# A change to a kernel

A Trainium2 kernel in raw Bass for eight cores. Each change is traced through the code before it is run; then its result is given, and at the end why.

## The inputs

From the reference program:

~~~python
kernel_name = 'mk_prb_d1_jaxref_r8_5e906a'
~~~

The reference program's inputs, by name, type and shape, before any split over the cores:

~~~text
L0_attn_x: float32 [2, 1024, 512]
L0_attn_Wq: float32 [512, 16, 32]
L0_attn_bq: float32 [16, 32]
L0_attn_Wk: float32 [512, 16, 8]
L0_attn_bk: float32 [16, 8]
L0_attn_Wv: float32 [512, 16, 8]
L0_attn_bv: float32 [16, 8]
L0_ffn_w1: float32 [1792, 512]
L0_ffn_w1_scale: float32 [14, 4]
L0_ffn_w3: float32 [1792, 512]
L0_ffn_w3_scale: float32 [14, 4]
L0_ffn_w2: float32 [512, 1792]
L0_ffn_w2_scale: float32 [4, 14]
~~~

## The kernel

This version passes the check below.

~~~python
from contextlib import ExitStack
import concourse.bass as bass
from concourse import mybir
F32 = mybir.dt.float32
BF16 = mybir.dt.bfloat16
F32R = mybir.dt.float32r
ALU = mybir.AluOpType
ACT = mybir.ActivationFunctionType
AX = mybir.AxisListType
CORES = 8
P = 128
EPS = 1e-5
WARM_UP, WARM_UP_MORE = 10, 4
GATE, UP, DOWN = 0, 1, 2
def fused_block(nc: bass.Bass, x, scales, biases, wq, wkv_all, first_gate, first_up, gu_all, dn_all, out):
    T, E = x.shape
    NBLK = dn_all.shape[0]
    MATS = 3
    KB = E // P
    TILES = T // P
    DH = wkv_all.shape[3]
    REP = wq.shape[2] // DH
    HKV = 8
    D = DH // HKV
    SCALES = MATS * KB
    BANK = 512
    QKV = 3 * DH
    GU_RING, DN_RING, H_RING = 4, 4, 4
    LAST = NBLK - 1
    BIAS_LO = 32
    BY_MATRIX = 4
    assert TILES == 2 and T <= BANK and DH == P and DH * REP == E == BANK and TILES * 2 * DH <= BANK
    assert NBLK * SCALES <= BANK and NBLK == 14 and biases.shape == (REP, QKV)
    EXP_STEP = 8
    STEADY = 4
    SCALE_AT = {n: [n + 3] for n in range(4, EXP_STEP)} | {n: [n + 2] for n in range(EXP_STEP + 1, NBLK - 2)}
    SPLIT_AT = {n: [n + 2] for n in range(4, NBLK - 2)}
    DN_AT = {n: [n - 1] for n in range(4, NBLK - 3)} | {NBLK - 3: [NBLK - 4, NBLK - 3], NBLK - 2: [NBLK - 2, LAST]}
    DN_SCALED_BY_DVE = [0, 1, EXP_STEP]
    DOWN_AT = {n: [n - 2] for n in range(2, NBLK)}
    LN_STEPS = ["stats0", "moments0", "less_mean0", "stats1", "moments1", "half", "guess", "square", "newton", "rstd"]
    VALUES_READ = 10
    x_tiles = x.rearrange("(t p) e -> t p e", p=P)
    out_tiles = out.rearrange("(t p) e -> t p e", p=P)
    def upto(blocks, n):
        return sum(b <= n for b in blocks)
    def gu_count(n, m):
        return 2 * n + m + 1 if n < BY_MATRIX else BY_MATRIX + n + 1
    def hi_count(n, m):
        return gu_count(n, m) - 1
    with ExitStack() as ctx:
        def sb(name, shape, dt=F32):
            return ctx.enter_context(nc.sbuf_tensor(name, shape, dt))
        def ps(name, shape):
            return ctx.enter_context(nc.psum_tensor(name, shape, F32))
        def sem(name):
            return ctx.enter_context(nc.semaphore(name))
        acc = sb("acc", [P, TILES, E])
        xn = sb("xn", [P, TILES, E])
        xT_hi = sb("xT_hi", [P, KB, T], F32R)
        xT_lo = sb("xT_lo", [P, KB, T], F32R)
        w_raw = sb("w_raw", [P, NBLK, MATS, E])
        gu_hi = sb("gu_hi", [P, GU_RING, 2, E], F32R)
        gu_lo = sb("gu_lo", [P, GU_RING, 2, E], F32R)
        dn_hi = sb("dn_hi", [P, DN_RING, E], F32R)
        dn_lo = sb("dn_lo", [P, DN_RING, E], F32R)
        gate = sb("gate", [P, H_RING, T])
        h_hi = sb("h_hi", [P, H_RING, T], F32R)
        h_lo = sb("h_lo", [P, H_RING, T], F32R)
        wq_raw = sb("wq_raw", [P, KB, DH * REP])
        wq_sum = sb("wq_sum", [P, KB, DH])
        wkv = sb("wkv", [P, KB, 2, DH])
        wqkv_hi = sb("wqkv_hi", [P, KB, 3, DH], F32R)
        wqkv_lo = sb("wqkv_lo", [P, KB, 3, DH], F32R)
        scale_row = sb("scale_row", [P, NBLK * SCALES])
        bias_raw = sb("bias_raw", [BIAS_LO + REP, QKV])
        bias_parts = sb("bias_parts", [BIAS_LO + REP, QKV], F32R)
        scale = sb("scale", [P, NBLK, SCALES])
        warm_up = sb("warm_up", [P, BANK], BF16)
        ident = sb("ident", [P, P])
        ones = sb("ones", [P, P])
        ones_r = sb("ones_r", [BIAS_LO + REP, P], F32R)
        query = sb("query", [P, TILES, DH])
        scores = sb("scores", [P, TILES, D, D])
        top = sb("top", [P, TILES, D])
        total = sb("total", [P, TILES, D])
        att_out = sb("att_out", [P, TILES, DH])
        stats = sb("stats", [P, TILES, 6])
        mean_var = sb("mean_var", [P, TILES, 2])
        less_mean = sb("less_mean", [P, 1])
        half, std, guess, square, newton, rstd = (
            sb(s, [P, TILES]) for s in ("half", "std", "guess", "square", "newton", "rstd"))
        eps = sb("eps", [P, 1])
        warm = sb("warm", [P, 2])
        products = wq_raw[:].rearrange("p kb n -> p (kb n)")
        ps_g = ps("ps_g", [P, 2, BANK])
        ps_u = ps("ps_u", [P, 2, BANK])
        ps_y = ps("ps_y", [P, TILES, BANK])
        ps_kv = ps("ps_kv", [P, TILES, 2 * DH])
        ps_scale = ps("ps_scale", [P, BANK])
        KB_HALVES = (slice(0, KB // 2), slice(KB // 2, KB))
        COL_HALVES = (slice(0, E // 2), slice(E // 2, E))
        x_turned = [b.rearrange("p (kb t) -> p kb t", t=T) for b in (ps_y[:, 0], ps_u[:, 1])]
        scale_ps = ps_scale[:, 0:NBLK * SCALES].rearrange("p (n s) -> p n s", n=NBLK)
        OUT_PIECES = [(0, slice(0, E), ps_y[:, 0]), (1, slice(0, E // 2), ps_kv[:, 0, 0:E // 2]),
                      (1, slice(E // 2, E), ps_scale[:, 0:E // 2])]
        x_in = [sem(f"x_in{t}") for t in range(TILES)]
        gu_in = [sem(f"gu_in{n}") for n in range(NBLK)]
        dn_in = [sem(f"dn_in{n}") for n in range(NBLK)]
        up0_in, scales_in, bias_in, wkv_in, wq_in, stored = (
            sem(s) for s in ("up0_in", "scales_in", "bias_in", "wkv_in", "wq_in", "stored"))
        bias_cleared, warm_up_set, eps_set, ones_set, row_cleared, ident_set, ln_ops, sqrt_done, centred, xn_act_done, xn_dve_done, t_done = (
            sem(s) for s in ("bias_cleared", "warm_up_set", "eps_set", "ones_set", "row_cleared", "ident_set", "ln_ops", "sqrt_done", "centred",
                             "xn_act_done", "xn_dve_done", "t_done"))
        xhi_done, xlo_done, ones_r_set, bias_hi_done, bias_lo_done = (
            sem(s) for s in ("xhi_done", "xlo_done", "ones_r_set", "bias_hi_done", "bias_lo_done"))
        scale_spread, scale_copied = (sem(s) for s in ("scale_spread", "scale_copied"))
        gu_scaled, gate0_hi_done, gu_hi_done, gu_lo_done = (
            sem(s) for s in ("gu_scaled", "gate0_hi_done", "gu_hi_done", "gu_lo_done"))
        dn_scaled_dve, dn_scaled_act, dn_hi_done, dn_lo_done = (
            sem(s) for s in ("dn_scaled_dve", "dn_scaled_act", "dn_hi_done", "dn_lo_done"))
        wkv_hi_done, wkv_lo_done, wq_summed, wq_hi_done, wq_lo_done = (
            sem(s) for s in ("wkv_hi_done", "wkv_lo_done", "wq_summed", "wq_hi_done", "wq_lo_done"))
        g_done, u_done, silu_done, prod_done, hhi_done, hlo_done, y_done, tile_done, most_added, acc_done = (
            sem(s) for s in ("g_done", "u_done", "silu_done", "prod_done", "hhi_done", "hlo_done", "y_done", "tile_done",
                             "most_added", "acc_done"))
        qkv_done, query_moved, kv_moved, att_ops, exp_ready, exp_done = (
            sem(s) for s in ("qkv_done", "query_moved", "kv_moved", "att_ops", "exp_ready", "exp_done"))
        block = ctx.enter_context(nc.Block())
        def by_kb(w):
            return w.rearrange("p (kb n) -> p kb n", kb=KB)
        def scale_operand(scales_of_block, first, count):
            return scales_of_block[:, first:first + count].unsqueeze(2).broadcast_to([P, count, P])
        @block.sync
        def _(sp):
            def load_gate_up(n):
                sp.dma_start(w_raw[:, n, GATE:UP + 1], gu_all[n - 1]).then_inc(gu_in[n], 16)
            def load_down(n):
                sp.dma_start(w_raw[:, n, DOWN], dn_all[n]).then_inc(dn_in[n], 16)
            for t in range(TILES):
                sp.dma_start(acc[:, t], x_tiles[t]).then_inc(x_in[t], 16)
            sp.dma_start(w_raw[:, 0, GATE], first_gate).then_inc(gu_in[0], 16)
            sp.dma_start(w_raw[:, 0, UP], first_up).then_inc(up0_in, 16)
            load_gate_up(1)
            load_gate_up(2)
            load_down(0)
            load_gate_up(3)
            load_down(1)
            sp.dma_start(wkv[:], wkv_all).then_inc(wkv_in, 16)
            sp.dma_start(wq_raw[:], wq).then_inc(wq_in, 16)
            for n in range(4, NBLK):
                load_gate_up(n)
                load_down(n - 2)
            load_down(LAST - 1)
            load_down(LAST)
            for i, (t, cols, _) in enumerate(OUT_PIECES):
                sp.wait_ge(acc_done, i + 1)
                sp.dma_start(out_tiles[t][:, cols], acc[:, t, cols]).then_inc(stored, 16)
            sp.wait_ge(stored, 16 * len(OUT_PIECES))
        @block.tensor
        def _(pe):
            def warm(count):
                for _i in range(count):
                    pe.matmul(ps_g[:, 0, :], warm_up[:, 0:P], warm_up[:], start=True, stop=True)
            def transpose_half(half):
                for t in (1, 0):
                    if t:
                        pe.wait_ge(xn_dve_done, half + 1)
                    else:
                        pe.wait_ge(xn_act_done, half + 1)
                    for i in range(KB // 2):
                        kb = KB_HALVES[half].start + i
                        last = pe.transpose(x_turned[half][:, i, t * P:(t + 1) * P], xn[:, t, kb * P:(kb + 1) * P], ident[:])
                last.then_inc(t_done, 1)
            def spread_scales():
                pe.wait_ge(scales_in, 16)
                pe.wait_ge(ones_set, 1)
                pe.matmul(ps_scale[:, 0:NBLK * SCALES], ones[:], scale_row[:], start=True, stop=True
                          ).then_inc(scale_spread, 1)
            def keys_values_queries_of(t):
                return ps_g[:, 1, 0:QKV] if t else ps_kv[:].rearrange("p t n -> p (t n)")[:, 0:QKV]
            def spread_biases(t):
                pe.matmul(keys_values_queries_of(t), ones_r[:], bias_parts[:], start=True, stop=False)
            def keys_values_queries(t):
                cols = slice(t * P, (t + 1) * P)
                to = keys_values_queries_of(t)
                parts = [(kb, a, w) for a, w in ((xT_hi, wqkv_hi), (xT_lo, wqkv_hi), (xT_hi, wqkv_lo)) for kb in range(KB)]
                for i, (kb, a, w) in enumerate(parts):
                    if i == 0:
                        pe.wait_ge(wkv_hi_done, 1)
                        pe.wait_ge(wq_hi_done, 1)
                    if i == 2 * KB:
                        pe.wait_ge(wkv_lo_done, 1)
                        pe.wait_ge(wq_lo_done, 1)
                    last = pe.matmul(to, a[:, kb, cols], w[:, kb].rearrange("p m n -> p (m n)"), start=False,
                                     stop=(i == len(parts) - 1))
                last.then_inc(qkv_done, 1)
            def first_gate_up():
                for w, xt, m, first, final in ((gu_hi, xT_hi, GATE, True, False), (gu_hi, xT_hi, UP, True, False),
                                               (gu_lo, xT_hi, GATE, False, False), (gu_hi, xT_lo, GATE, False, True),
                                               (gu_hi, xT_lo, UP, False, False), (gu_lo, xT_hi, UP, False, True)):
                    ps_m, done = (ps_g, g_done) if m == GATE else (ps_u, u_done)
                    if first and m == GATE:
                        pe.wait_ge(gate0_hi_done, 1)
                    elif first:
                        pe.wait_ge(bias_lo_done, 1)
                        spread_biases(0)
                        pe.wait_ge(gu_hi_done, hi_count(0, UP))
                    if w is gu_lo:
                        pe.wait_ge(gu_lo_done, gu_count(0, m))
                    if xt is xT_lo and m == GATE:
                        pe.wait_ge(xlo_done, 2)
                    for kb in range(KB):
                        if first and m == GATE:
                            pe.wait_ge(xhi_done, kb // (KB // 2) + 1)
                        last = pe.matmul(ps_m[:, 0, 0:T], w[:, 0, m, kb * P:(kb + 1) * P], xt[:, kb, :],
                                         start=first and kb == 0, stop=final and kb == KB - 1)
                    if final:
                        last.then_inc(done, 1)
            def gate_up(n):
                for m, ps_m, done, freed in ((GATE, ps_g, g_done, silu_done), (UP, ps_u, u_done, hlo_done)):
                    if n >= 2:
                        pe.wait_ge(freed, n - 1)
                    pe.wait_ge(gu_hi_done, hi_count(n, m))
                    parts = [(kb, w, xt) for w, xt in ((gu_hi, xT_hi), (gu_hi, xT_lo), (gu_lo, xT_hi))
                             for kb in range(KB)]
                    for i, (kb, w, xt) in enumerate(parts):
                        if i == 2 * KB:
                            pe.wait_ge(gu_lo_done, gu_count(n, m))
                        last = pe.matmul(ps_m[:, n % 2, 0:T], w[:, n % GU_RING, m, kb * P:(kb + 1) * P], xt[:, kb, :],
                                         start=(i == 0), stop=(i == len(parts) - 1))
                    last.then_inc(done, 1)
            def down_parts(n):
                hi, lo = h_hi[:, n % H_RING], h_lo[:, n % H_RING]
                w_hi, w_lo = dn_hi[:, n % DN_RING], dn_lo[:, n % DN_RING]
                return [(hi, w_hi), (lo, w_hi), (hi, w_lo)]
            def down_tile(n, t, to, cols=slice(0, E), first=False, final=False):
                for i, (h, w) in enumerate(down_parts(n)):
                    if i == 1:
                        pe.wait_ge(hlo_done, n + 1)
                    if i == 2:
                        pe.wait_ge(dn_lo_done, n + 1)
                    last = pe.matmul(to, h[:, t * P:(t + 1) * P], w[:, cols], start=first and i == 0,
                                     stop=final and i == 2)
                return last
            def wait_down(n):
                pe.wait_ge(dn_hi_done, n + 1)
                pe.wait_ge(hhi_done, n + 1)
            def down(n):
                wait_down(n)
                for t in range(TILES):
                    last = down_tile(n, t, ps_y[:, t], first=n == 0, final=n == LAST - 2 and t == 1)
                last.then_inc(y_done, 1)
            def last_downs():
                wait_down(LAST - 1)
                pe.wait_ge(att_ops, VALUES_READ)
                pe.wait_ge(gu_scaled, gu_count(LAST, UP))
                for t, cols, to in OUT_PIECES:
                    down_tile(LAST - 1, t, to, cols, first=t == 1)
                    if t == 0:
                        wait_down(LAST)
                    down_tile(LAST, t, to, cols, final=True).then_inc(tile_done, 1)
            pe.wait_ge(warm_up_set, 1)
            warm(WARM_UP)
            spread_scales()
            warm(WARM_UP_MORE)
            pe.wait_ge(ident_set, 1)
            for half in range(2):
                transpose_half(half)
            first_gate_up()
            for n in range(1, NBLK):
                gate_up(n)
                for earlier in DOWN_AT.get(n, []):
                    down(earlier)
                if n == 3:
                    keys_values_queries(0)
                    pe.wait_ge(silu_done, n + 1)
                    spread_biases(1)
                    keys_values_queries(1)
                if n == 4:
                    pe.wait_ge(kv_moved, 1)
            last_downs()
        @block.scalar
        def _(act):
            def square_roots():
                act.wait_ge(ln_ops, LN_STEPS.index("moments1") + 1)
                nc.scalar.activation(std[:], mean_var[:, :, 1], ACT.Sqrt, bias=eps[:]).then_inc(sqrt_done, 1)
            def centre():
                act.wait_ge(ln_ops, LN_STEPS.index("less_mean0") + 1)
                nc.scalar.activation(xn[:, 0], acc[:, 0], ACT.Identity, bias=less_mean[:]).then_inc(centred, 1)
            def normalize():
                act.wait_ge(centred, 1)
                act.wait_ge(ln_ops, LN_STEPS.index("rstd") + 1)
                for cols in COL_HALVES:
                    nc.scalar.mul(xn[:, 0, cols], xn[:, 0, cols], rstd[:, 0:1]).then_inc(xn_act_done, 1)
            def key_value_weights_hi():
                act.wait_ge(wkv_in, 16)
                nc.scalar.copy(wqkv_hi[:, :, 0:2], wkv[:]).then_inc(wkv_hi_done, 1)
            def query_weights_hi():
                act.wait_ge(wq_summed, 1)
                nc.scalar.copy(wqkv_hi[:, :, 2], wq_sum[:]).then_inc(wq_hi_done, 1)
            def x_hi(half):
                act.wait_ge(t_done, half + 1)
                nc.scalar.copy(xT_hi[:, KB_HALVES[half]], x_turned[half]).then_inc(xhi_done, 1)
            def copy_scales():
                act.wait_ge(scale_spread, 1)
                nc.scalar.copy(scale[:], scale_ps).then_inc(scale_copied, 1)
            def matrix_hi(n, m):
                act.wait_ge(gu_scaled, gu_count(n, m))
                nc.scalar.copy(gu_hi[:, n, m], w_raw[:, n, m]).then_inc(gu_hi_done, 1)
            def gate_up_hi(n):
                act.wait_ge(gu_scaled, gu_count(n, UP))
                if n >= GU_RING:
                    act.wait_ge(u_done, n - GU_RING + 1)
                nc.scalar.copy(gu_hi[:, n % GU_RING], w_raw[:, n, GATE:UP + 1]).then_inc(gu_hi_done, 1)
            def down_scale(n):
                act.wait_ge(dn_in[n], 16)
                for j in range(KB):
                    w = w_raw[:, n, DOWN, j * P:(j + 1) * P]
                    s = DOWN * KB + j
                    last = nc.scalar.mul(w, w, scale[:, n, s:s + 1])
                last.then_inc(dn_scaled_act, 1)
            def down_hi(n):
                if n not in DN_SCALED_BY_DVE:
                    act.wait_ge(dn_scaled_act, n + 1 - upto(DN_SCALED_BY_DVE, n))
                else:
                    act.wait_ge(dn_scaled_dve, upto(DN_SCALED_BY_DVE, n))
                if n >= DN_RING:
                    act.wait_ge(y_done, n - DN_RING + 1)
                nc.scalar.copy(dn_hi[:, n % DN_RING], w_raw[:, n, DOWN]).then_inc(dn_hi_done, 1)
            def move_queries_keys_values():
                act.wait_ge(qkv_done, TILES)
                both = ps_kv[:].rearrange("p t n -> p (t n)")
                nc.scalar.copy(query[:, 0], both[:, 2 * DH:QKV]).then_inc(query_moved, 1)
                nc.scalar.copy(query[:, 1], ps_g[:, 1, 2 * DH:QKV]).then_inc(query_moved, 1)
                act.wait_ge(query_moved, TILES)
                nc.scalar.copy(ps_kv[:, 1], ps_g[:, 1, 0:2 * DH]).then_inc(kv_moved, 1)
            def silu(n):
                act.wait_ge(g_done, n + 1)
                if n >= H_RING:
                    act.wait_ge(prod_done, n - H_RING + 1)
                nc.scalar.activation(gate[:, n % H_RING], ps_g[:, n % 2, 0:T], ACT.Silu).then_inc(silu_done, 1)
            def hidden_hi(n):
                act.wait_ge(prod_done, n + 1)
                if n >= H_RING:
                    act.wait_ge(y_done, n - H_RING + 1)
                nc.scalar.copy(h_hi[:, n % H_RING], ps_u[:, n % 2, 0:T]).then_inc(hhi_done, 1)
            act.wait_ge(row_cleared, 1)
            act.dma_start(scale_row[0:1, :], scales).then_inc(scales_in, 16)
            act.wait_ge(bias_cleared, 1)
            for row in (0, BIAS_LO):
                act.dma_start(bias_raw[row:row + REP], biases).then_inc(bias_in, 16)
            act.wait_ge(eps_set, 1)
            nc.scalar.activation(warm[:, 0:1], eps[:], ACT.Sqrt, bias=eps[:])
            centre()
            square_roots()
            copy_scales()
            normalize()
            x_hi(0)
            x_hi(1)
            matrix_hi(0, UP)
            nc.scalar.activation(warm[:, 1:2], eps[:], ACT.Silu)
            matrix_hi(1, GATE)
            matrix_hi(1, UP)
            silu(0)
            matrix_hi(2, GATE)
            matrix_hi(2, UP)
            hidden_hi(0)
            down_hi(0)
            silu(1)
            matrix_hi(3, GATE)
            matrix_hi(3, UP)
            hidden_hi(1)
            down_hi(1)
            silu(2)
            key_value_weights_hi()
            hidden_hi(2)
            query_weights_hi()
            silu(3)
            gate_up_hi(4)
            down_scale(2)
            down_hi(2)
            gate_up_hi(5)
            move_queries_keys_values()
            for n in range(STEADY, NBLK):
                silu(n)
                hidden_hi(n - 1)
                if n == EXP_STEP:
                    act.wait_ge(exp_ready, 1)
                    nc.scalar.activation(scores[:], scores[:], ACT.Exp, scale=float(D) ** -0.5).then_inc(exp_done, 1)
                for b in DN_AT.get(n, []):
                    if b not in DN_SCALED_BY_DVE:
                        down_scale(b)
                    down_hi(b)
                for later in SPLIT_AT.get(n, []):
                    gate_up_hi(later)
            hidden_hi(LAST)
        @block.gpsimd
        def _(pool):
            def gate_up_lo(n):
                pool.wait_ge(gu_hi_done, hi_count(n, UP))
                nc.gpsimd.tensor_tensor(gu_lo[:, n % GU_RING], w_raw[:, n, GATE:UP + 1],
                                        gu_hi[:, n % GU_RING].bitcast(F32), ALU.subtract).then_inc(gu_lo_done, 1)
            def down_lo(n):
                pool.wait_ge(dn_hi_done, n + 1)
                nc.gpsimd.tensor_tensor(dn_lo[:, n % DN_RING], w_raw[:, n, DOWN], dn_hi[:, n % DN_RING].bitcast(F32),
                                        ALU.subtract).then_inc(dn_lo_done, 1)
            nc.gpsimd.memset(scale_row[:], 0.0).then_inc(row_cleared, 1)
            nc.gpsimd.memset(bias_raw[:], 0.0).then_inc(bias_cleared, 1)
            nc.gpsimd.memset(eps[:], EPS).then_inc(eps_set, 1)
            nc.gpsimd.memset(ones[:], 1.0).then_inc(ones_set, 1)
            pool.wait_ge(ones_set, 1)
            nc.gpsimd.affine_select(ident[:], ones[:], pattern=[[-1, P]], base=0, channel_multiplier=1,
                                    compare_op=ALU.is_equal, fill=0.0).then_inc(ident_set, 1)
            nc.gpsimd.tensor_copy(ones_r[:], ones[0:BIAS_LO + REP, :]).then_inc(ones_r_set, 1)
            pool.wait_ge(ones_r_set, 1)
            pool.wait_ge(bias_in, 2 * 16)
            nc.gpsimd.tensor_copy(bias_parts[:], bias_raw[:]).then_inc(bias_hi_done, 1)
            pool.wait_ge(bias_hi_done, 1)
            low = bias_parts[BIAS_LO:BIAS_LO + REP]
            nc.gpsimd.tensor_tensor(low, bias_raw[BIAS_LO:BIAS_LO + REP], low.bitcast(F32), ALU.subtract
                                    ).then_inc(bias_lo_done, 1)
            pool.wait_ge(bias_lo_done, 1)
            pool.wait_ge(xn_dve_done, 2)
            pool.wait_ge(gate0_hi_done, 1)
            nc.gpsimd.tensor_tensor(gu_lo[:, 0, GATE], w_raw[:, 0, GATE], gu_hi[:, 0, GATE].bitcast(F32), ALU.subtract
                                    ).then_inc(gu_lo_done, 1)
            for n in range(BY_MATRIX):
                for m in (GATE, UP)[n == 0:]:
                    pool.wait_ge(gu_hi_done, hi_count(n, m))
                    nc.gpsimd.tensor_tensor(gu_lo[:, n, m], w_raw[:, n, m], gu_hi[:, n, m].bitcast(F32), ALU.subtract
                                            ).then_inc(gu_lo_done, 1)
                if n >= 2:
                    down_lo(n - 2)
            pool.wait_ge(wkv_hi_done, 1)
            nc.gpsimd.tensor_tensor(wqkv_lo[:, :, 0:2], wkv[:], wqkv_hi[:, :, 0:2].bitcast(F32), ALU.subtract
                                    ).then_inc(wkv_lo_done, 1)
            gate_up_lo(4)
            down_lo(2)
            gate_up_lo(5)
            for n in range(STEADY, NBLK):
                for b in DN_AT.get(n, []):
                    down_lo(b)
                for later in SPLIT_AT.get(n, []):
                    gate_up_lo(later)
        @block.vector
        def _(dve):
            def layernorm():
                def behind(*steps):
                    dve.wait_ge(ln_ops, max(LN_STEPS.index(step) + 1 for step in steps))
                dve.wait_ge(x_in[0], 16)
                nc.vector.bn_stats(stats[:, 0], acc[:, 0]).then_inc(ln_ops, 1)
                behind("stats0")
                nc.vector.bn_aggr(mean_var[:, 0], stats[:, 0]).then_inc(ln_ops, 1)
                behind("moments0")
                nc.vector.tensor_scalar(less_mean[:], mean_var[:, 0, 0:1], -1.0, None, ALU.mult).then_inc(ln_ops, 1)
                dve.wait_ge(x_in[1], 16)
                nc.vector.bn_stats(stats[:, 1], acc[:, 1]).then_inc(ln_ops, 1)
                behind("stats1")
                nc.vector.bn_aggr(mean_var[:, 1], stats[:, 1]).then_inc(ln_ops, 1)
                behind("moments1")
                nc.vector.tensor_scalar(half[:], mean_var[:, :, 1], EPS, -0.5, ALU.add, ALU.mult).then_inc(ln_ops, 1)
                dve.wait_ge(sqrt_done, 1)
                nc.vector.reciprocal(guess[:], std[:]).then_inc(ln_ops, 1)
                behind("guess")
                nc.vector.tensor_tensor(square[:], guess[:], guess[:], ALU.mult).then_inc(ln_ops, 1)
                behind("half", "square")
                nc.vector.tensor_tensor(newton[:], square[:], half[:], ALU.mult).then_inc(ln_ops, 1)
                behind("newton")
                nc.vector.scalar_tensor_tensor(rstd[:], newton[:], 1.5, guess[:], ALU.add, ALU.mult).then_inc(ln_ops, 1)
            def normalize():
                dve.wait_ge(ln_ops, LN_STEPS.index("rstd") + 1)
                for cols in COL_HALVES:
                    nc.vector.tensor_scalar(xn[:, 1, cols], acc[:, 1, cols], mean_var[:, 1, 0:1], rstd[:, 1:2],
                                            ALU.subtract, ALU.mult).then_inc(xn_dve_done, 1)
            def first_gate_hi():
                dve.wait_ge(gu_scaled, 1)
                nc.vector.tensor_copy(gu_hi[:, 0, GATE], w_raw[:, 0, GATE]).then_inc(gate0_hi_done, 1)
            def x_lo(half):
                dve.wait_ge(xhi_done, half + 1)
                kbs = KB_HALVES[half]
                nc.vector.tensor_tensor(xT_lo[:, kbs], x_turned[half], xT_hi[:, kbs].bitcast(F32), ALU.subtract
                                        ).then_inc(xlo_done, 1)
            def scale_matrix(n, m):
                if m == GATE:
                    dve.wait_ge(gu_in[n], 16)
                elif n == 0:
                    dve.wait_ge(up0_in, 16)
                if n == 0 and m == GATE:
                    dve.wait_ge(scale_copied, 1)
                w = by_kb(w_raw[:, n, m])
                nc.vector.tensor_tensor(w, w, scale_operand(scale_ps[:, n], m * KB, KB), ALU.mult
                                        ).then_inc(gu_scaled, 1)
            def scale_gate_up(n):
                dve.wait_ge(gu_in[n], 16)
                w = w_raw[:, n, GATE:UP + 1].rearrange("p m (kb n) -> p (m kb) n", kb=KB)
                nc.vector.tensor_tensor(w, w, scale_operand(scale_ps[:, n], 0, 2 * KB), ALU.mult).then_inc(gu_scaled, 1)
            def scale_down(n):
                dve.wait_ge(dn_in[n], 16)
                w = by_kb(w_raw[:, n, DOWN])
                nc.vector.tensor_tensor(w, w, scale_operand(scale_ps[:, n], DOWN * KB, KB), ALU.mult
                                        ).then_inc(dn_scaled_dve, 1)
            def hidden_product(n):
                dve.wait_ge(silu_done, n + 1)
                dve.wait_ge(u_done, n + 1)
                up = ps_u[:, n % 2, 0:T]
                nc.vector.tensor_tensor(up, gate[:, n % H_RING], up, ALU.mult).then_inc(prod_done, 1)
            def hidden_lo(n):
                dve.wait_ge(hhi_done, n + 1)
                if n >= H_RING:
                    dve.wait_ge(y_done, n - H_RING + 1)
                nc.vector.tensor_tensor(h_lo[:, n % H_RING], ps_u[:, n % 2, 0:T], h_hi[:, n % H_RING].bitcast(F32),
                                        ALU.subtract).then_inc(hlo_done, 1)
            def sum_query_weights():
                dve.wait_ge(wq_in, 16)
                nc.vector.tensor_reduce(wq_sum[:], wq_raw[:].rearrange("p kb (n r) -> p kb n r", r=REP), AX.X,
                                        ALU.add).then_inc(wq_summed, 1)
            def query_weights_lo():
                dve.wait_ge(wq_hi_done, 1)
                nc.vector.tensor_tensor(wqkv_lo[:, :, 2], wq_sum[:], wqkv_hi[:, :, 2].bitcast(F32), ALU.subtract
                                        ).then_inc(wq_lo_done, 1)
            att = [0]
            def att_op(ins):
                att[0] += 1
                ins.then_inc(att_ops, 1)
            def att_wait():
                dve.wait_ge(att_ops, att[0])
            deh = products.rearrange("p (d e h) -> p d e h", d=D, e=D)
            dhe = products.rearrange("p (d h e) -> p d h e", d=D, h=HKV)
            def key_products(t):
                if t == 0:
                    dve.wait_ge(kv_moved, 1)
                else:
                    att_wait()
                q = query[:, t].rearrange("p (d h) -> p d h", d=D)
                k = ps_kv[:, t, 0:DH].rearrange("p (e h) -> p e h", e=D)
                att_op(nc.vector.tensor_tensor(deh, q.unsqueeze(2).broadcast_to([P, D, D, HKV]),
                                               k.unsqueeze(1).broadcast_to([P, D, D, HKV]), ALU.mult))
            def score_sums(t):
                att_wait()
                att_op(nc.vector.tensor_reduce(scores[:, t], deh, AX.X, ALU.add))
            def subtract_top():
                att_wait()
                att_op(nc.vector.tensor_reduce(top[:], scores[:], AX.X, ALU.max))
                att_wait()
                nc.vector.tensor_tensor(scores[:], scores[:], top[:].unsqueeze(3).broadcast_to([P, TILES, D, D]),
                                        ALU.subtract).then_inc(exp_ready, 1)
            def softmax_total():
                dve.wait_ge(exp_done, 1)
                att_op(nc.vector.tensor_reduce(total[:], scores[:], AX.X, ALU.add))
                att_wait()
                att_op(nc.vector.reciprocal(total[:], total[:]))
            def value_products(t):
                att_wait()
                v = ps_kv[:, t, DH:2 * DH].rearrange("p (e h) -> p h e", e=D)
                att_op(nc.vector.tensor_tensor(dhe, scores[:, t].unsqueeze(2).broadcast_to([P, D, HKV, D]),
                                               v.unsqueeze(1).broadcast_to([P, D, HKV, D]), ALU.mult))
            def value_sums(t):
                att_wait()
                att_op(nc.vector.tensor_reduce(att_out[:, t].rearrange("p (d h) -> p d h", d=D), dhe, AX.X, ALU.add))
            def add_attention():
                att_wait()
                o = att_out[:].rearrange("p t (d h) -> p t d h", d=D)
                att_op(nc.vector.tensor_tensor(o, o, total[:].unsqueeze(3).broadcast_to([P, TILES, D, HKV]), ALU.mult))
                att_wait()
                a = acc[:].rearrange("p t (n r) -> p t n r", r=REP)
                att_op(nc.vector.tensor_tensor(a, a, att_out[:].unsqueeze(3).broadcast_to([P, TILES, DH, REP]),
                                               ALU.add))
            after_step = {
                4: [lambda: score_sums(0)],
                5: [lambda: key_products(1)],
                6: [lambda: score_sums(1)],
                7: [subtract_top],
                8: [softmax_total, lambda: value_products(0)],
                9: [lambda: value_sums(0)],
                10: [lambda: value_products(1)],
                11: [lambda: value_sums(1)],
                12: [add_attention],
            }
            nc.vector.memset(warm_up[:], 0.0).then_inc(warm_up_set, 1)
            layernorm()
            normalize()
            scale_matrix(0, GATE)
            first_gate_hi()
            scale_matrix(0, UP)
            x_lo(0)
            x_lo(1)
            for n, m in ((1, GATE), (1, UP), (2, GATE), (2, UP)):
                scale_matrix(n, m)
            hidden_product(0)
            scale_down(0)
            scale_matrix(3, GATE)
            hidden_lo(0)
            scale_matrix(3, UP)
            scale_down(1)
            hidden_product(1)
            hidden_lo(1)
            hidden_product(2)
            hidden_lo(2)
            sum_query_weights()
            query_weights_lo()
            scale_gate_up(4)
            hidden_product(3)
            scale_gate_up(5)
            scale_gate_up(6)
            key_products(0)
            for n in range(STEADY, NBLK):
                hidden_lo(n - 1)
                hidden_product(n)
                for later in SCALE_AT.get(n, []):
                    scale_gate_up(later)
                for piece in after_step.get(n, []):
                    piece()
                if n == EXP_STEP:
                    scale_down(n)
            hidden_lo(LAST)
            att_wait()
            dve.wait_ge(y_done, LAST - 1)
            nc.vector.tensor_tensor(acc[:, 1], acc[:, 1], ps_y[:, 1], ALU.add).then_inc(most_added, 1)
            for i, (t, cols, summed) in enumerate(OUT_PIECES):
                dve.wait_ge(tile_done, i + 1)
                if i == 1:
                    dve.wait_ge(most_added, 1)
                nc.vector.tensor_tensor(acc[:, t, cols], acc[:, t, cols], summed, ALU.add).then_inc(acc_done, 1)
def kernel(L0_attn_x, L0_attn_Wq, L0_attn_bq, L0_attn_Wk, L0_attn_bk, L0_attn_Wv, L0_attn_bv,
           L0_ffn_w1, L0_ffn_w1_scale, L0_ffn_w3, L0_ffn_w3_scale, L0_ffn_w2, L0_ffn_w2_scale):
    import numpy as np
    import concourse.bacc as bacc
    from concourse.bass_utils import run_bass_kernel_spmd
    def rows_first(w):
        n, k = w.shape
        return w.reshape(n // P, P, k // P, P).transpose(0, 3, 2, 1).reshape(n // P, P, k)
    def k_blocks(w):
        w = np.asarray(w)
        return w.reshape(w.shape[0] // P, P, -1).transpose(1, 0, 2)
    x = np.asarray(L0_attn_x)
    x_parts = x.reshape(CORES, -1, x.shape[-1])
    w1, w3, w2 = (np.asarray(w) for w in (L0_ffn_w1, L0_ffn_w3, L0_ffn_w2))
    inter, dim = w1.shape
    gate_rows, up_rows = rows_first(w1), rows_first(w3)
    scales = np.concatenate([np.asarray(L0_ffn_w1_scale), np.asarray(L0_ffn_w3_scale),
                             np.asarray(L0_ffn_w2_scale).T], axis=1)
    bq, bk, bv = (np.asarray(b).reshape(-1) for b in (L0_attn_bq, L0_attn_bk, L0_attn_bv))
    kv = bk.size
    biases = np.zeros((bq.size // kv, 3 * kv), np.float32)
    biases[0, :2 * kv] = np.concatenate([bk, bv])
    biases[:, 2 * kv:] = bq.reshape(kv, -1).T
    shared = {
        "scales": scales.reshape(1, -1), "biases": biases, "wq": k_blocks(L0_attn_Wq), "wkv_all": np.stack([k_blocks(L0_attn_Wk), k_blocks(L0_attn_Wv)], axis=2),
        "first_gate": gate_rows[0], "first_up": up_rows[0], "gu_all": np.stack([gate_rows[1:], up_rows[1:]], axis=2),
        "dn_all": w2.T.reshape(inter // P, P, dim),
    }
    shared = {name: np.ascontiguousarray(a) for name, a in shared.items()}
    in_maps = [{"x": np.ascontiguousarray(part), **shared} for part in x_parts]
    nc = bacc.Bacc("TRN2", target_bir_lowering=False, num_devices=1)
    args = [nc.dram_tensor(name, a.shape, mybir.dt.from_np(a.dtype), kind="ExternalInput").ap()
            for name, a in in_maps[0].items()]
    out = nc.dram_tensor("out", x_parts[0].shape, F32, kind="ExternalOutput").ap()
    fused_block(nc, *args, out)
    result = run_bass_kernel_spmd(nc, in_maps, core_ids=list(range(CORES)))
    return np.stack([r["out"] for r in result.results]).reshape(x.shape)
~~~

## The check

Each version is built for the chip and then run in the instruction-level simulator with its race detector on. The run must end, and the outputs must be finite and agree with the reference within bounds. A version can fail by a data race, a semaphore race, a deadlock, NaN or inf, wrong values, a read of memory that it has not written, or a refusal by the build. The simulator fills memory that was never written with NaN and refuses most reads of bytes that still belong to an earlier tile.

## Change 1, to the kernel above

~~~diff
--- before.py
+++ after.py
@@ -35,10 +35,10 @@
     STEADY = 4
     SCALE_AT = {n: [n + 3] for n in range(4, EXP_STEP)} | {n: [n + 2] for n in range(EXP_STEP + 1, NBLK - 2)}
     SPLIT_AT = {n: [n + 2] for n in range(4, NBLK - 2)}
-    DN_AT = {n: [n - 1] for n in range(4, NBLK - 3)} | {NBLK - 3: [NBLK - 4, NBLK - 3], NBLK - 2: [NBLK - 2, LAST]}
+    DN_AT = {n: [n - 1] for n in range(4, NBLK - 2)} | {NBLK - 2: [NBLK - 3, NBLK - 2], LAST: [LAST]}
     DN_SCALED_BY_DVE = [0, 1, EXP_STEP]
     DOWN_AT = {n: [n - 2] for n in range(2, NBLK)}
-    LN_STEPS = ["stats0", "moments0", "less_mean0", "stats1", "moments1", "half", "guess", "square", "newton", "rstd"]
+    LN_STEPS = ["stats0", "moments0", "less_mean0", "stats1", "moments1", "variance", "inverse", "guess", "newton", "rstd"]
     VALUES_READ = 10
     x_tiles = x.rearrange("(t p) e -> t p e", p=P)
     out_tiles = out.rearrange("(t p) e -> t p e", p=P)
@@ -46,8 +46,11 @@
         return sum(b <= n for b in blocks)
     def gu_count(n, m):
         return 2 * n + m + 1 if n < BY_MATRIX else BY_MATRIX + n + 1
+    FIRST = [(0, GATE), (0, UP), (1, GATE)]
+    def scaled_count(n, m):
+        return gu_count(n, m) - ((n, m) > (1, GATE))
     def hi_count(n, m):
-        return gu_count(n, m) - 1
+        return gu_count(n, m) - len(FIRST)
     with ExitStack() as ctx:
         def sb(name, shape, dt=F32):
             return ctx.enter_context(nc.sbuf_tensor(name, shape, dt))
@@ -62,6 +65,7 @@
         w_raw = sb("w_raw", [P, NBLK, MATS, E])
         gu_hi = sb("gu_hi", [P, GU_RING, 2, E], F32R)
         gu_lo = sb("gu_lo", [P, GU_RING, 2, E], F32R)
+        gate1 = sb("gate1", [P, E])
         dn_hi = sb("dn_hi", [P, DN_RING, E], F32R)
         dn_lo = sb("dn_lo", [P, DN_RING, E], F32R)
         gate = sb("gate", [P, H_RING, T])
@@ -73,13 +77,13 @@
         wqkv_hi = sb("wqkv_hi", [P, KB, 3, DH], F32R)
         wqkv_lo = sb("wqkv_lo", [P, KB, 3, DH], F32R)
         scale_row = sb("scale_row", [P, NBLK * SCALES])
-        bias_raw = sb("bias_raw", [BIAS_LO + REP, QKV])
-        bias_parts = sb("bias_parts", [BIAS_LO + REP, QKV], F32R)
+        bias_raw = sb("bias_raw", [P, QKV])
+        bias_parts = sb("bias_parts", [P, QKV], F32R)
         scale = sb("scale", [P, NBLK, SCALES])
         warm_up = sb("warm_up", [P, BANK], BF16)
         ident = sb("ident", [P, P])
         ones = sb("ones", [P, P])
-        ones_r = sb("ones_r", [BIAS_LO + REP, P], F32R)
+        ones_r = sb("ones_r", [P, P], F32R)
         query = sb("query", [P, TILES, DH])
         scores = sb("scores", [P, TILES, D, D])
         top = sb("top", [P, TILES, D])
@@ -88,8 +92,8 @@
         stats = sb("stats", [P, TILES, 6])
         mean_var = sb("mean_var", [P, TILES, 2])
         less_mean = sb("less_mean", [P, 1])
-        half, std, guess, square, newton, rstd = (
-            sb(s, [P, TILES]) for s in ("half", "std", "guess", "square", "newton", "rstd"))
+        variance, inverse, std, guess, newton, rstd = (
+            sb(s, [P, TILES]) for s in ("variance", "inverse", "std", "guess", "newton", "rstd"))
         eps = sb("eps", [P, 1])
         warm = sb("warm", [P, 2])
         products = wq_raw[:].rearrange("p kb n -> p (kb n)")
@@ -115,8 +119,8 @@
         xhi_done, xlo_done, ones_r_set, bias_hi_done, bias_lo_done = (
             sem(s) for s in ("xhi_done", "xlo_done", "ones_r_set", "bias_hi_done", "bias_lo_done"))
         scale_spread, scale_copied = (sem(s) for s in ("scale_spread", "scale_copied"))
-        gu_scaled, gate0_hi_done, gu_hi_done, gu_lo_done = (
-            sem(s) for s in ("gu_scaled", "gate0_hi_done", "gu_hi_done", "gu_lo_done"))
+        gu_scaled, gate1_scaled, first_hi_done, gu_hi_done, gu_lo_done = (
+            sem(s) for s in ("gu_scaled", "gate1_scaled", "first_hi_done", "gu_hi_done", "gu_lo_done"))
         dn_scaled_dve, dn_scaled_act, dn_hi_done, dn_lo_done = (
             sem(s) for s in ("dn_scaled_dve", "dn_scaled_act", "dn_hi_done", "dn_lo_done"))
         wkv_hi_done, wkv_lo_done, wq_summed, wq_hi_done, wq_lo_done = (
@@ -196,32 +200,40 @@
                                      stop=(i == len(parts) - 1))
                 last.then_inc(qkv_done, 1)
             def first_gate_up():
-                for w, xt, m, first, final in ((gu_hi, xT_hi, GATE, True, False), (gu_hi, xT_hi, UP, True, False),
-                                               (gu_lo, xT_hi, GATE, False, False), (gu_hi, xT_lo, GATE, False, True),
-                                               (gu_hi, xT_lo, UP, False, False), (gu_lo, xT_hi, UP, False, True)):
-                    ps_m, done = (ps_g, g_done) if m == GATE else (ps_u, u_done)
-                    if first and m == GATE:
-                        pe.wait_ge(gate0_hi_done, 1)
-                    elif first:
-                        pe.wait_ge(bias_lo_done, 1)
-                        spread_biases(0)
-                        pe.wait_ge(gu_hi_done, hi_count(0, UP))
-                    if w is gu_lo:
-                        pe.wait_ge(gu_lo_done, gu_count(0, m))
-                    if xt is xT_lo and m == GATE:
-                        pe.wait_ge(xlo_done, 2)
+                matrices = ((GATE, ps_g, g_done), (UP, ps_u, u_done))
+                halves = [range(half * KB // 2, (half + 1) * KB // 2) for half in range(2)]
+                for m, ps_m, _done in matrices:
+                    pe.wait_ge(first_hi_done, FIRST.index((0, m)) + 1)
+                    for half in range(2):
+                        if m == GATE:
+                            pe.wait_ge(xhi_done, half + 1)
+                        for kb in halves[half]:
+                            pe.matmul(ps_m[:, 0, 0:T], gu_hi[:, 0, m, kb * P:(kb + 1) * P], xT_hi[:, kb, :],
+                                      start=kb == 0, stop=False)
+                def low_weights(m, ps_m, final):
+                    pe.wait_ge(gu_lo_done, gu_count(0, m))
                     for kb in range(KB):
-                        if first and m == GATE:
-                            pe.wait_ge(xhi_done, kb // (KB // 2) + 1)
-                        last = pe.matmul(ps_m[:, 0, 0:T], w[:, 0, m, kb * P:(kb + 1) * P], xt[:, kb, :],
-                                         start=first and kb == 0, stop=final and kb == KB - 1)
-                    if final:
-                        last.then_inc(done, 1)
+                        last = pe.matmul(ps_m[:, 0, 0:T], gu_lo[:, 0, m, kb * P:(kb + 1) * P], xT_hi[:, kb, :],
+                                         start=False, stop=final and kb == KB - 1)
+                    return last
+                low_weights(GATE, ps_g, False)
+                for half in range(2):
+                    pe.wait_ge(xlo_done, half + 1)
+                    for m, ps_m, done in matrices:
+                        for kb in halves[half]:
+                            last = pe.matmul(ps_m[:, 0, 0:T], gu_hi[:, 0, m, kb * P:(kb + 1) * P], xT_lo[:, kb, :],
+                                             start=False, stop=m == GATE and kb == KB - 1)
+                        if m == GATE and half:
+                            last.then_inc(done, 1)
+                low_weights(UP, ps_u, True).then_inc(u_done, 1)
             def gate_up(n):
                 for m, ps_m, done, freed in ((GATE, ps_g, g_done, silu_done), (UP, ps_u, u_done, hlo_done)):
                     if n >= 2:
                         pe.wait_ge(freed, n - 1)
-                    pe.wait_ge(gu_hi_done, hi_count(n, m))
+                    if (n, m) in FIRST:
+                        pe.wait_ge(first_hi_done, FIRST.index((n, m)) + 1)
+                    else:
+                        pe.wait_ge(gu_hi_done, hi_count(n, m))
                     parts = [(kb, w, xt) for w, xt in ((gu_hi, xT_hi), (gu_hi, xT_lo), (gu_lo, xT_hi))
                              for kb in range(KB)]
                     for i, (kb, w, xt) in enumerate(parts):
@@ -254,7 +266,7 @@
             def last_downs():
                 wait_down(LAST - 1)
                 pe.wait_ge(att_ops, VALUES_READ)
-                pe.wait_ge(gu_scaled, gu_count(LAST, UP))
+                pe.wait_ge(gu_scaled, scaled_count(LAST, UP))
                 for t, cols, to in OUT_PIECES:
                     down_tile(LAST - 1, t, to, cols, first=t == 1)
                     if t == 0:
@@ -267,6 +279,8 @@
             pe.wait_ge(ident_set, 1)
             for half in range(2):
                 transpose_half(half)
+            pe.wait_ge(bias_lo_done, 1)
+            spread_biases(0)
             first_gate_up()
             for n in range(1, NBLK):
                 gate_up(n)
@@ -306,13 +320,20 @@
                 act.wait_ge(scale_spread, 1)
                 nc.scalar.copy(scale[:], scale_ps).then_inc(scale_copied, 1)
             def matrix_hi(n, m):
-                act.wait_ge(gu_scaled, gu_count(n, m))
+                act.wait_ge(gu_scaled, scaled_count(n, m))
                 nc.scalar.copy(gu_hi[:, n, m], w_raw[:, n, m]).then_inc(gu_hi_done, 1)
             def gate_up_hi(n):
-                act.wait_ge(gu_scaled, gu_count(n, UP))
+                act.wait_ge(gu_scaled, scaled_count(n, UP))
                 if n >= GU_RING:
                     act.wait_ge(u_done, n - GU_RING + 1)
                 nc.scalar.copy(gu_hi[:, n % GU_RING], w_raw[:, n, GATE:UP + 1]).then_inc(gu_hi_done, 1)
+            def scale_second_gate():
+                act.wait_ge(gu_in[1], 16)
+                for kb in range(KB):
+                    cols = slice(kb * P, (kb + 1) * P)
+                    s = GATE * KB + kb
+                    last = nc.scalar.mul(gate1[:, cols], w_raw[:, 1, GATE, cols], scale[:, 1, s:s + 1])
+                last.then_inc(gate1_scaled, 1)
             def down_scale(n):
                 act.wait_ge(dn_in[n], 16)
                 for j in range(KB):
@@ -358,9 +379,8 @@
             normalize()
             x_hi(0)
             x_hi(1)
-            matrix_hi(0, UP)
             nc.scalar.activation(warm[:, 1:2], eps[:], ACT.Silu)
-            matrix_hi(1, GATE)
+            scale_second_gate()
             matrix_hi(1, UP)
             silu(0)
             matrix_hi(2, GATE)
@@ -412,7 +432,7 @@
             pool.wait_ge(ones_set, 1)
             nc.gpsimd.affine_select(ident[:], ones[:], pattern=[[-1, P]], base=0, channel_multiplier=1,
                                     compare_op=ALU.is_equal, fill=0.0).then_inc(ident_set, 1)
-            nc.gpsimd.tensor_copy(ones_r[:], ones[0:BIAS_LO + REP, :]).then_inc(ones_r_set, 1)
+            nc.gpsimd.tensor_copy(ones_r[:], ones[:]).then_inc(ones_r_set, 1)
             pool.wait_ge(ones_r_set, 1)
             pool.wait_ge(bias_in, 2 * 16)
             nc.gpsimd.tensor_copy(bias_parts[:], bias_raw[:]).then_inc(bias_hi_done, 1)
@@ -421,12 +441,16 @@
             nc.gpsimd.tensor_tensor(low, bias_raw[BIAS_LO:BIAS_LO + REP], low.bitcast(F32), ALU.subtract
                                     ).then_inc(bias_lo_done, 1)
             pool.wait_ge(bias_lo_done, 1)
-            pool.wait_ge(xn_dve_done, 2)
-            pool.wait_ge(gate0_hi_done, 1)
-            nc.gpsimd.tensor_tensor(gu_lo[:, 0, GATE], w_raw[:, 0, GATE], gu_hi[:, 0, GATE].bitcast(F32), ALU.subtract
-                                    ).then_inc(gu_lo_done, 1)
-            for n in range(BY_MATRIX):
-                for m in (GATE, UP)[n == 0:]:
+            for n, m, scaled in ((0, GATE, w_raw[:, 0, GATE]), (0, UP, w_raw[:, 0, UP]), (1, GATE, gate1[:])):
+                if n:
+                    pool.wait_ge(gate1_scaled, 1)
+                else:
+                    pool.wait_ge(gu_scaled, scaled_count(n, m))
+                pool.wait_ge(first_hi_done, FIRST.index((n, m)) + 1)
+                nc.gpsimd.tensor_tensor(gu_lo[:, n, m], scaled, gu_hi[:, n, m].bitcast(F32), ALU.subtract
+                                        ).then_inc(gu_lo_done, 1)
+            for n in range(1, BY_MATRIX):
+                for m in (GATE, UP)[n == 1:]:
                     pool.wait_ge(gu_hi_done, hi_count(n, m))
                     nc.gpsimd.tensor_tensor(gu_lo[:, n, m], w_raw[:, n, m], gu_hi[:, n, m].bitcast(F32), ALU.subtract
                                             ).then_inc(gu_lo_done, 1)
@@ -459,13 +483,14 @@
                 behind("stats1")
                 nc.vector.bn_aggr(mean_var[:, 1], stats[:, 1]).then_inc(ln_ops, 1)
                 behind("moments1")
-                nc.vector.tensor_scalar(half[:], mean_var[:, :, 1], EPS, -0.5, ALU.add, ALU.mult).then_inc(ln_ops, 1)
+                nc.vector.tensor_scalar(variance[:], mean_var[:, :, 1], EPS, None, ALU.add).then_inc(ln_ops, 1)
+                behind("variance")
+                nc.vector.reciprocal(inverse[:], variance[:]).then_inc(ln_ops, 1)
                 dve.wait_ge(sqrt_done, 1)
-                nc.vector.reciprocal(guess[:], std[:]).then_inc(ln_ops, 1)
+                behind("inverse")
+                nc.vector.tensor_tensor(guess[:], std[:], inverse[:], ALU.mult).then_inc(ln_ops, 1)
                 behind("guess")
-                nc.vector.tensor_tensor(square[:], guess[:], guess[:], ALU.mult).then_inc(ln_ops, 1)
-                behind("half", "square")
-                nc.vector.tensor_tensor(newton[:], square[:], half[:], ALU.mult).then_inc(ln_ops, 1)
+                nc.vector.scalar_tensor_tensor(newton[:], guess[:], -0.5, std[:], ALU.mult, ALU.mult).then_inc(ln_ops, 1)
                 behind("newton")
                 nc.vector.scalar_tensor_tensor(rstd[:], newton[:], 1.5, guess[:], ALU.add, ALU.mult).then_inc(ln_ops, 1)
             def normalize():
@@ -475,7 +500,14 @@
                                             ALU.subtract, ALU.mult).then_inc(xn_dve_done, 1)
             def first_gate_hi():
                 dve.wait_ge(gu_scaled, 1)
-                nc.vector.tensor_copy(gu_hi[:, 0, GATE], w_raw[:, 0, GATE]).then_inc(gate0_hi_done, 1)
+                nc.vector.tensor_copy(gu_hi[:, 0, GATE], w_raw[:, 0, GATE]).then_inc(first_hi_done, 1)
+            def scaled_hi(n, m):
+                if n == 0:
+                    dve.wait_ge(up0_in, 16)
+                else:
+                    dve.wait_ge(gu_in[n], 16)
+                nc.vector.tensor_tensor(by_kb(gu_hi[:, n, m]), by_kb(w_raw[:, n, m]), scale_operand(scale_ps[:, n], m * KB, KB),
+                                        ALU.mult).then_inc(first_hi_done, 1)
             def x_lo(half):
                 dve.wait_ge(xhi_done, half + 1)
                 kbs = KB_HALVES[half]
@@ -484,8 +516,6 @@
             def scale_matrix(n, m):
                 if m == GATE:
                     dve.wait_ge(gu_in[n], 16)
-                elif n == 0:
-                    dve.wait_ge(up0_in, 16)
                 if n == 0 and m == GATE:
                     dve.wait_ge(scale_copied, 1)
                 w = by_kb(w_raw[:, n, m])
@@ -582,10 +612,12 @@
             normalize()
             scale_matrix(0, GATE)
             first_gate_hi()
+            scaled_hi(0, UP)
             scale_matrix(0, UP)
             x_lo(0)
             x_lo(1)
-            for n, m in ((1, GATE), (1, UP), (2, GATE), (2, UP)):
+            scaled_hi(1, GATE)
+            for n, m in ((1, UP), (2, GATE), (2, UP)):
                 scale_matrix(n, m)
             hidden_product(0)
             scale_down(0)
@@ -598,8 +630,8 @@
             hidden_product(2)
             hidden_lo(2)
             sum_query_weights()
+            scale_gate_up(4)
             query_weights_lo()
-            scale_gate_up(4)
             hidden_product(3)
             scale_gate_up(5)
             scale_gate_up(6)
~~~

### Trace

1. Hunks in order.
- `DN_AT`: 4..11 give [n-1], 12 gives [11, 12], 13 gives [13].
- `LN_STEPS`: still ten names, with new middle ones.
- `FIRST`, `scaled_count` and `hi_count`: new offsets.
- `gate1` [128, 512] fp32 is new; `bias_raw`, `bias_parts`, `ones_r` grow to 128 partitions; `variance` and `inverse` replace `half` and `square`.
- Semaphores `gate1_scaled` and `first_hi_done` replace `gate0_hi_done`.
- `first_gate_up` is rewritten; `gate_up` gets two kinds of wait; `spread_biases(0)` moves before it.
- ACT drops `matrix_hi(0, UP)` and `matrix_hi(1, GATE)` and gains `scale_second_gate`.
- Pool splits three first matrices from their own sources; its `xn_dve_done` wait goes.
- DVE: new Newton arithmetic, `scaled_hi`, two `scale_matrix` waits moved, and `query_weights_lo` after `scale_gate_up(4)`.

2. `gu_scaled` counts. DVE increments for (0,G)=1, (0,U)=2, (1,U)=3, (2,G)=4, (2,U)=5, (3,G)=6, (3,U)=7, then blocks 4..13 give 8..17. `scaled_count` gives (0,U)=2, (1,U)=4-1=3, (3,U)=7, block 4 = 9-1=8, block 13 = 18-1=17. The final wait before PE overwrites `ps_scale` is 17, which is reached. It covers the last DVE read of that bank, since `scale_down(8)` is issued at n=8 and `scale_gate_up(13)` at n=11.

3. High-part counts. `first_hi_done` goes 1 (`first_gate_hi`), 2 (`scaled_hi(0, UP)`), 3 (`scaled_hi(1, GATE)`), all on DVE, matching `FIRST.index(...) + 1`. `gu_hi_done` is incremented by ACT: (1,U)=1, (2,G)=2, (2,U)=3, (3,G)=4, (3,U)=5, block 4=6, block 13=15. `hi_count` gives 4-3=1, 2, 3, 4, 5, 9-3=6, 18-3=15. `gu_lo_done` on Pool goes (0,G)=1, (0,U)=2, (1,G)=3, (1,U)=4 and onward, equal to `gu_count`. Each semaphore has one producer engine.

4. Input waits. Does `scale_matrix(0, UP)` start before its DMA? It follows `scaled_hi(0, UP)` with `dve.wait_ge(up0_in, 16)`. `scale_matrix(1, UP)` has no wait of its own but follows `scaled_hi(1, GATE)`, which waits `gu_in[1]` for both matrices. `scale_copied` is waited in `scale_matrix(0, GATE)` before any new DVE read of `ps_scale`, so the ACT and DVE reads of that bank do not meet.

5. In-place hazard. `scaled_hi(0, UP)` reads `w_raw[:, 0, UP]`, and the next DVE instruction, `scale_matrix(0, UP)`, writes it in place with no wait. Is that write-after-read a race? The Trainium skill's VectorE page says the next op does not start until the pipe has emptied, and warns only that read-after-write is unsafe. The second instruction reads the raw weights, not the output of the first, so there is no read-after-write. One doubt remains: the kernel puts `query_moved` between a read and a write on ACT, so the detector might be stricter. By the stated hardware order it is likely safe.

6. `gate1`. ACT reads `scale`, which ACT itself wrote in `copy_scales`. Is that read-after-write covered? After the copy, ACT's `normalize` increments `xn_act_done`; PE waits for it before the transposes and increments `t_done`; `x_hi` waits `t_done`. ACT is strict FIFO, and the later `mul` completes after the copy. So the copy is complete before `scale_second_gate`. `w_raw[:, 1, GATE]` is only read (by ACT and DVE) and never scaled in place; no later reader expects scaled data there, as the Pool loop begins with (1, UP). Pool reads `gate1` after `gate1_scaled` 1, incremented on the last of four `mul`s, and `gu_hi[:, 1, GATE]` after `first_hi_done` 3. Both engines form the same fp32 product, so high plus low restores it.

7. `scaled_hi` operands: one SBUF tensor and one PSUM broadcast, F32R output in SBUF. This respects the limit of one PSUM tensor input. All matmul operands remain F32R pairs.

8. `first_gate_up` with KB=4: halves are 0..1 and 2..3. GATE starts at kb=0 in ps_g bank 0, UP at kb=0 in ps_u bank 0. Then low gate weights (`gu_lo_done` 1), then `xlo_done` 1 and 2 with GATE and UP. GATE stops at kb=3 in half 1 and increments `g_done`. Low up weights wait for 2, stop, and increment `u_done`. Each matrix gets all three products once. Banks are distinct, so neither start clears the other.

9. Does `gate_up(1)` overwrite `x_turned[1]` in ps_u bank 1 too early? PE passed `xlo_done` 2, which follows both `x_hi(1)` and `x_lo(1)`. Ring slot 0 reuse at `gate_up_hi(4)` waits `u_done` 1. That follows every PE read of the slot, and through `gu_lo_done` 2 the Pool reads too.

10. Biases. `spread_biases(0)` waits `bias_lo_done`, then starts the ps_kv bank. Nothing else starts that bank before `keys_values_queries(0)`. All 128 rows of `bias_raw` are cleared before the DMAs to rows 0..3 and 32..35, and `bias_parts` and `ones_r` are copied whole. The additional rows contribute ones times zero. Pool's chain needs only `bias_in`, and ACT issues those DMAs before any wait on PE, so no cycle appears.

11. Layernorm. Increments are stats0, moments0, less_mean0, stats1, moments1, variance=6, inverse=7, guess=8, newton=9, rstd=10. With V = var + eps, guess = s/V and newton = -0.5·s²/V, which equals -0.5·V·guess². Then rstd = guess·(1.5 + newton), the proper Newton step. `behind("inverse")` and `sqrt_done` guard the inputs.

12. Startup order. DVE `x_lo` needs `xhi_done`, ACT needs only the transposes. PE needs `first_hi_done` 2 and `gu_lo_done` 2; both come from work that does not wait on PE's group. ACT's `matrix_hi(1, UP)` needs `gu_scaled` 3, past `x_lo(1)`, which needs only `xhi_done`. No loop.

13. `DN_AT`. At ACT n=12, `down_hi(11)` needs `y_done` 8 and `down_hi(12)` needs 9, that is down(8), issued in PE's trip 10. At n=13 `down_hi(13)` needs 10, down(9), from trip 11. PE's down(11) in trip 13 needs `dn_hi_done` 12, given at ACT n=12. `last_downs` needs 13 and 14, given at n=12 and n=13. Pool follows the same list.

14. Moving `query_weights_lo` behind `scale_gate_up(4)` adds only a wait on `gu_in[4]`, whose DMA SP issues without waiting. PE's `wq_lo_done` wait still resolves.

15. Space is about 204,000 bytes per partition of about 212,800, leaving around 9,000 bytes.

16. Weighing. No count, bank or ordering fault was found. The riskiest new access is the in-place write to `w_raw[:, 0, UP]` directly behind its read. Next is ACT's read of `scale`, closed by `act.wait_ge(t_done, half + 1)`. The forecast is a pass, with the leftover risk in how the detector treats same-engine reads.

Verdict before the run: it passes the check (chance of passing: 83 in 100).

### Result

The version passed the check. It also gave the right result on a Trainium2 chip.

## Why change 1 passed

A near version deadlocked:

~~~text
DeadlockException: Deadlock detected!
simulate(): machine quiescent with 12 timeline(s) still parked — deadlock:
  Core 0: PE is stuck at I-730 (Matmult, kernel.py:255): gu_scaled (Sem155) is 17 and must be >= 18. Everything found on this core that adds to it has run; DVE I-1259 (TensorTensor, kernel.py:527) is the last in program order.
  Core 0: PL is stuck at I-1305 (EventSemaphore, just after kernel.py:426): barrier_Pool_Activation_PE_DVE_SP_gather (Sem96) is 1 and must be >= 4. PE I-1298 (Drain, just after kernel.py:255) would add 1, but comes 20 instructions after I-730, where PE is stuck; 2 more instructions would add to it.
[cut]
~~~

From that version to this one:

~~~diff
--- before.py
+++ after.py
@@ -49,5 +49,5 @@
     FIRST = [(0, GATE), (0, UP), (1, GATE)]
     def scaled_count(n, m):
-        return gu_count(n, m) - 1 if (n, m) > (1, GATE) else n * 2 + m + 1
+        return gu_count(n, m) - ((n, m) > (1, GATE))
     def hi_count(n, m):
         return gu_count(n, m) - len(FIRST)
@@ -267,5 +267,5 @@
                 wait_down(LAST - 1)
                 pe.wait_ge(att_ops, VALUES_READ)
-                pe.wait_ge(gu_scaled, gu_count(LAST, UP))
+                pe.wait_ge(gu_scaled, scaled_count(LAST, UP))
                 for t, cols, to in OUT_PIECES:
                     down_tile(LAST - 1, t, to, cols, first=t == 1)
~~~

The change takes one increment away from `gu_scaled`. Block 1's gate no longer passes through `scale_matrix`: the DVE list is now `((1, UP), (2, GATE), (2, UP))`, and `scaled_hi(1, GATE)` adds to `first_hi_done` instead. DVE therefore adds 7 for blocks 0 to 3 and 10 for blocks 4 to 13, which makes 17. Every later wait has to drop by one as well.

`last_downs` does so with `pe.wait_ge(gu_scaled, scaled_count(LAST, UP))`: `gu_count(LAST, UP)` is 4 + 13 + 1 = 18, and `scaled_count` takes off 1. The near version kept `gu_count` there. Its message reads "gu_scaled (Sem155) is 17 and must be >= 18", and says that everything found on the core that adds to it has run. PE stays parked, and the Pool barrier line is a consequence. The other differing line, the body of `scaled_count`, is inert: `n * 2 + m + 1` equals `gu_count` for the first three matrices.

In the earlier passing kernel the 18 was right, because `scale_matrix(1, GATE)` was still called. The deciding rule comes from the code and the message: a wait may not ask for more than the increments issued.

The trace in hindsight. The forecast was right. Step 2 decided it: it counted `gu_scaled` from 1 to 17 and matched that with the final wait, the very place where the near version stopped. Step 3's counts, step 13's `y_done` values and step 15's space total recount the same. Apart from step 5's, which its ground does not carry, no step's conclusion about the change is false, but two supporting remarks are. Step 7 says that all matmul operands are F32R pairs, yet `warm` multiplies BF16 `warm_up` and `spread_scales` multiplies fp32 `ones` and `scale_row`; the change touches neither. Step 5 gives only half of the VectorE page, which also says that a next op that is not held starts earlier, so an emptied pipe is not assured there. For the detector the pass shows only that this in-place write of `w_raw[:, 0, UP]` directly behind its read on DVE was not reported; it does not settle step 5's doubt that the detector might be stricter. The chip run gave the right result too. No step rested on left-out lines.

To carry over. When a matrix leaves the path that increments a shared counting semaphore, recount the producer's total and check every wait on that semaphore, including a lone one near the end of another engine's program.
